# A change to a kernel

A Trainium2 kernel in Tile for eight cores. Each change is traced through the code before it is run; then its result is given, and at the end why.

## The inputs

From the reference program:

~~~python
kernel_name = 'mk_decoder_postln_d1_seqx_r4_ec7d72'
~~~

The reference program's inputs, by name, type and shape, before any split over the cores:

~~~text
x: bfloat16 [16, 256, 512]
ctx_2048: bfloat16 [16, 256, 512]
L0_attn_Wq: bfloat16 [512, 512]
L0_attn_bq: bfloat16 [512]
L0_attn_Bq: bfloat16 [16, 512]
L0_attn_Aq: bfloat16 [512, 16]
L0_attn_Wk: bfloat16 [512, 512]
L0_attn_bk: bfloat16 [512]
L0_attn_Bk: bfloat16 [16, 512]
L0_attn_Ak: bfloat16 [512, 16]
L0_attn_Wv: bfloat16 [512, 512]
L0_attn_bv: bfloat16 [512]
L0_attn_Bv: bfloat16 [16, 512]
L0_attn_Av: bfloat16 [512, 16]
L0_attn_Wo: bfloat16 [512, 512]
L0_attn_bo: bfloat16 [512]
L0_attn_Bo: bfloat16 [16, 512]
L0_attn_Ao: bfloat16 [512, 16]
L0_xattn_Wq: bfloat16 [256, 256]
L0_xattn_bq: bfloat16 [256]
L0_xattn_Wk: bfloat16 [256, 256]
L0_xattn_bk: bfloat16 [256]
L0_xattn_Wv: bfloat16 [256, 256]
L0_xattn_bv: bfloat16 [256]
L0_xattn_Wo: bfloat16 [256, 256]
L0_xattn_bo: bfloat16 [256]
L0_ffn_w_gating: bfloat16 [2, 512, 2048]
L0_ffn_w_linear: bfloat16 [2048, 512]
~~~

## The kernel

This version passes the check below. Parts that the changes do not touch are left out, as marked.

~~~python
from collections import deque
import numpy as np
from concourse import bass, mybir
AF = mybir.ActivationFunctionType
OP = mybir.AluOpType
AX = mybir.AxisListType
F32 = mybir.dt.float32
BF = mybir.dt.bfloat16
FH = mybir.dt.float16
I16 = mybir.dt.int16
I32 = mybir.dt.int32
CORES = ("core_a", "core_b", "hbm")
def input_shard_spec():
    return {
        "x": (CORES, None, None),
        "ctx_2048": (CORES, None, None),
        "L0_ffn_w_gating": (None, None, CORES),
        "L0_ffn_w_linear": (CORES, None),
        **{f"L0_attn_W{n}": (("core_a", "core_b"), "hbm") for n in "qkvo"},
        **{f"L0_attn_A{n}": (("core_a", "core_b"), None) for n in "qkvo"},
        **{f"L0_attn_B{n}": (None, "hbm") for n in "qkvo"},
    }
def _consts():
    c = np.zeros((128, 139), np.float32)
    c[:, 0:128] = np.eye(128)
    for p in range(128):
        if p % 32 == 0:
            c[p, 128] = 1.0
        if p < 64:
            c[p, 129 + p // 32] = 0.5
        c[p, 131 + p // 16] = 1.0
    return c
def kernel(tc, ins, outs):
    nc = tc.nc
    out = outs[0]
    P = 128
    SA_SCALE = 32.0 ** -0.5
    XA_SCALE = 0.25
    RNE_BF = 1.5 * 2.0 ** 27
    RNE_FH = 1.5 * 2.0 ** 30
    RNE_SUB = 1.5 * 2.0 ** 14
    SUB = 2.0 ** -6
    XA_LIMIT = 60.0
    table = nc.inline_tensor(_consts(), name="ktable")
    with tc.sbuf_pool(name="per", bufs=1) as per, \
         tc.sbuf_pool(name="wk", bufs=2) as wk, \
         tc.psum_pool(name="pss", bufs=2) as pss, \
         tc.psum_pool(name="psm", bufs=4) as psm:
        wpool = tc.sbuf_pool(name="mid", bufs=1)
        wt = wpool.__enter__()
        def mtile(shape=(128, 512), dt=F32):
            return psm.tile(list(shape), dt, tag="m", name="m")
        wnat = wt.tile([P, 4, 256], BF, name="wnat")
        anat = [wt.tile([P, 64], BF, name=f"anat{i}") for i in range(2)]
        bnat = [wt.tile([64, 256], BF, name=f"bnat{i}") for i in range(2)]
        warm = wt.tile([P, 1], F32, name="warm")
        nc.vector.memset(warm[:], 0.0)
        for i in range(2):
            nc.vector.memset(anat[i][:], 0.0)
            nc.vector.memset(bnat[i][:], 0.0)
        nc.scalar.activation(warm[:], warm[:], AF.Exp)
        xw = wk.tile([P, 4, 2, 256], BF, tag="big", name="xw", bufs=4)
        brow = wt.tile([8, P], BF, name="brow")
        brow2 = wt.tile([12, P], BF, name="brow2")
        tab = per.tile([P, 139], F32, name="tab")
        xn = wk.tile([P, 4, 512], BF, tag="r2", name="xn", bufs=1)
        ctx = per.tile([P, 4, 512], BF, name="ctx")
        bob = per.tile([P, 512], BF, name="bob")
        fw = wk.tile([P, 3072], BF, tag="big", name="fw", bufs=4)
        def load_w(eng, n):
            eng.dma_start(out=wnat[:, "qkvo".index(n), :], in_=ins["L0_attn_W" + n][:, :])
        def load_a(eng, n):
            i, m = divmod("qkvo".index(n), 2)
            eng.dma_start(out=anat[i][:, 32 * m:32 * m + 16], in_=ins["L0_attn_A" + n][:, :])
        def load_bm(eng, n):
            i, m = divmod("qkvo".index(n), 2)
            eng.dma_start(out=bnat[i][32 * m:32 * m + 16, :], in_=ins["L0_attn_B" + n][:, :])
        def load_x(eng, b):
            eng.dma_start(out=xn[:, 2 * b:2 * b + 2, :], in_=ins["x"][b, :, :].rearrange("(c p) d -> p c d", p=P))
        def load_b(eng, tile, nm, r0, k):
            eng.dma_start(out=tile[r0:r0 + k, :], in_=ins[nm][:].rearrange("(c p) -> c p", p=P))
        nc.scalar.dma_start(out=tab[:], in_=table[:])
# ... lines 83 to 102 left out
        nc.sync.dma_start(out=fw[:, 2048:3072].rearrange("p (c f) -> p c f", c=2),
                          in_=ins["L0_ffn_w_linear"][:, :].rearrange("(c p) f -> p c f", p=P))
        for (nm, r0, k) in (("L0_xattn_bq", 0, 2), ("L0_xattn_bk", 2, 2), ("L0_xattn_bo", 4, 2), ("L0_xattn_bv", 6, 2), ("L0_attn_bv", 8, 4)):
            load_b(nc.sync, brow2, nm, r0, k)
        nc.sync.dma_start(out=bob[:], in_=ins["L0_attn_bo"][:].partition_broadcast(P))
        nc.sync.dma_start(out=ctx[:], in_=ins["ctx_2048"][:, :, :].flatten_outer_dims().rearrange("(c p) d -> p c d", p=P))
        idb = per.tile([P, P], BF, name="idb")
        nc.vector.tensor_copy(idb[:], tab[:, 0:128])
        idh = per.tile([P, P], FH, name="idh")
        nc.vector.tensor_copy(idh[:], tab[:, 0:128])
        sel = per.tile([P, P], BF, name="sel")
        nc.vector.tensor_copy(sel[:], tab[:, 128:129].to_broadcast([P, P]))
        mhalf = per.tile([P, 2], F32, name="mhalf")
        nc.vector.memset(mhalf[:], -0.5)
        nmx = [per.tile([P, 2, 4, 32], BF, name=f"nmx{i}") for i in range(3)]
        for t in nmx:
            nc.vector.memset(t[:], 0.0)
        xv = [per.tile([P, 4, 16, 17], FH, name=f"xv{b}") for b in range(2)]
        va = [wt.tile([P, 2, 16, 33], FH, name=f"sav{b}") for b in range(2)]
        for b in range(2):
            nc.vector.memset(va[b][:, :, :, 32:33], 1.0)
            nc.vector.memset(xv[b][:, :, :, 16:17], 1.0)
        wall = per.tile([P, 8, 3072], BF, name="wall")
        def quant_weights(i):
            if True:
                w = fw[:, i * 1024:(i + 1) * 1024]
                fa = wt.tile([P, 1024], BF, tag="fa", name="fa", bufs=1)
                fb = wt.tile([P, 1024], BF, tag="fb", name="fb", bufs=1)
                nc.vector.tensor_scalar(fa[:].bitcast(I16), w.bitcast(I16), RNE_BF, RNE_BF, OP.add, OP.subtract)
                nc.vector.tensor_scalar(w, w, -SUB, SUB, OP.max, OP.min)
                nc.vector.tensor_scalar(w, w, RNE_SUB, RNE_SUB, OP.add, OP.subtract)
                nc.vector.tensor_scalar(fb[:], fa[:], -SUB, SUB, OP.max, OP.min)
                nc.vector.tensor_tensor(fa[:], fa[:], fb[:], OP.subtract)
                nc.vector.tensor_tensor(w, w, fa[:], OP.add)
        xT = wt.tile([P, 4, 512], BF, name="xT")
        def x_transpose(b):
            for half in range(2):
                pt = mtile([P, 2, 2, P], BF)
                for d2 in range(2):
                    for c in range(2):
                        dc = half * 2 + d2
                        nc.tensor.transpose(pt[:, d2, c, :], xn[:, b * 2 + c, dc * P:(dc + 1) * P], idb[:])
                nc.vector.tensor_copy(xT[:, half * 2:half * 2 + 2, b * 256:(b + 1) * 256], pt[:].rearrange("p a c t -> p a (c t)"))
        bcol = per.tile([P, 8], F32, name="bcol")
        bcol2 = per.tile([P, 12], F32, name="bcol2")
        mine = [wt.tile([P, 2, 2, P], FH, name=f"mine{i}") for i in range(2)]
        allw = [wt.tile([P, 8, 2, 2, P], FH, name=f"allw{i}") for i in range(2)]
        def weT(n, dc, mt=None):
            i, m = divmod("qkvo".index(n), 2)
            return allw[i][:, dc // 2::2, m, dc % 2, :] if mt is None else allw[i][:, 2 * mt + dc // 2, m, dc % 2, :]
        def weff(i):
            pa = mtile([64, P], BF)
            nc.tensor.transpose(pa[:], anat[i][:], idb[:])
            am = wt.tile([64, 2, P], BF, name=f"am{i}")
# ... lines 157 to 167 left out
        xwt = {}
        def xwT(n, cc, mt=None):
            return xwt[n][:, cc, :] if mt is None else xwt[n][:, cc, mt * P:(mt + 1) * P]
        def xweff(n, eng):
            xwt[n] = per.tile([P, 2, 256], BF, name="xwT" + n)
# ... lines 173 to 181 left out
        def gather(dst, src):
            with tc.collective(replica_groups=[list(range(8))], shared_outs=[dst], sems=1) as cc:
                (recv,) = cc.sems
                inc = cc.remote_dma_broadcast_einops(dst, src, remote_sem=recv, repeat="R p f -> S p R f")
                cc.wait_inc(recv, inc, acquire=[dst])
        def layernorm(src, *dsts):
            st = wk.tile([P, 6], F32, tag="st", name="st", bufs=3)
            mv = wk.tile([P, 2], F32, tag="mv", name="mv", bufs=3)
            rs = wk.tile([P, 1], F32, tag="rs", name="rs", bufs=3)
            nc.vector.bn_stats(st[:], src)
            nc.vector.bn_aggr(mv[:], st[:])
            nc.gpsimd.tensor_scalar(rs[:], mv[:, 1:2], 1e-5, 1.0, OP.add, OP.mult)
            nc.gpsimd.tensor_tensor(rs[:], rs[:], mhalf[:, 0:1], OP.pow)
            for d in dsts:
                nc.vector.tensor_scalar(d, src, mv[:, 0:1], rs[:], OP.subtract, OP.mult)
        x1h = [per.tile([P, 2, 512], FH, name=f"x1h_{b}") for b in range(2)]
        x2h = [per.tile([P, 2, 512], FH, name=f"x2h_{b}") for b in range(2)]
        xb = wt.tile([P, 4, 512], FH, name="xb")
        qT = [wt.tile([P, 4, 256], FH, name=f"saq{b}") for b in range(2)]
        kT = [wt.tile([P, 4, 256], FH, name=f"sak{b}") for b in range(2)]
        def sa_qk(b, i, mt2, eng):
            n, t = "qk"[i], (qT, kT)[i][b]
            tok = slice(b * 256, (b + 1) * 256)
            pq = mtile([P, 2, 256])
            for m in range(2):
                mt = mt2 * 2 + m
                for dc in range(4):
                    nc.tensor.matmul(pq[:, m, :], lhsT=weT(n, dc, mt), rhs=xT[:, dc, tok],
                                     start=(dc == 0), stop=(dc == 3), skip_group_check=True)
            if eng == "v":
                nc.vector.tensor_tensor(t[:, mt2 * 2:mt2 * 2 + 2, :], pq[:],
                                        bcol[:, i * 4 + mt2 * 2:i * 4 + mt2 * 2 + 2].unsqueeze(2).to_broadcast([P, 2, 256]), OP.add)
            else:
                for m in range(2):
                    mt = mt2 * 2 + m
                    nc.scalar.activation(t[:, mt, :], pq[:, m, :], AF.Identity, bias=bcol[:, i * 4 + mt:i * 4 + mt + 1])
        def evac(eng, dst, src):
            if eng == "v":
                nc.vector.tensor_copy(dst, src)
            else:
                nc.scalar.copy(dst, src)
        def sa_v(b, kc, eng):
            pv = mtile()
            for dc in range(4):
                nc.tensor.matmul(pv[:].rearrange("p (r o) -> p r o", r=4), lhsT=xT[:, dc, b * 256 + kc * P:b * 256 + (kc + 1) * P], rhs=weT("v", dc),
                                 start=(dc == 0), stop=(dc == 3))
            evac(eng, va[b][:, kc, :, 0:32], pv[:].rearrange("p (h e) -> p h e", e=32))
        def sa_max(i):
            k, j0 = i // 4, i % 4
            b, g = k // 4, k % 4
            ps = [mtile([P, 2, 256]) for _ in range(2)]
            for qc in range(2):
                for jj in range(2):
                    r = slice(32 * (j0 + jj), 32 * (j0 + jj) + 32)
                    nc.tensor.matmul(ps[jj][:, qc, :], lhsT=qT[b][r, g, qc * P:(qc + 1) * P], rhs=kT[b][r, g, :],
                                     start=True, stop=True, skip_group_check=True)
            for jj in range(2):
                nc.vector.tensor_reduce(nmx[k % 3][:, :, j0 + jj, 0], ps[jj][:], axis=AX.X, op=OP.max, negate=True)
        nmT = {}
        def sa_maxT(k):
            pn = mtile([P, 2, P], BF)
            for qc in range(2):
                nc.tensor.transpose(pn[:, qc, :], nmx[k % 3][:, qc, :, :].rearrange("p j g -> p (j g)"), idb[:])
            nmT[k] = wt.tile([P, 256], BF, tag="nmT", name="nmT", bufs=2)
            nc.vector.tensor_copy(nmT[k][:], pn[:].rearrange("p a b -> p (a b)"))
        pTs = {}
        def sa_exp(k, jp):
            b, g = k // 4, k % 4
            ps = pss.tile([P, 2, 2, 256], F32, tag="s", name="s2")
            for kc in range(2):
                for jj in range(2):
                    r = slice(32 * (jp * 2 + jj), 32 * (jp * 2 + jj) + 32)
                    nc.tensor.matmul(ps[:, jj, kc, :], lhsT=kT[b][r, g, kc * P:(kc + 1) * P], rhs=qT[b][r, g, :],
                                     start=True, stop=False, skip_group_check=True)
                for jj in range(2):
                    r = slice(32 * (jp * 2 + jj), 32 * (jp * 2 + jj) + 32)
                    nc.tensor.matmul(ps[:, jj, kc, :], lhsT=sel[r, :], rhs=nmT[k][r, :],
                                     start=False, stop=True, skip_group_check=True)
            pTs[k, jp] = wt.tile([P, 2, 2, 256], BF, tag="sapT", name="sapT", bufs=3)
            nc.scalar.activation(pTs[k, jp][:], ps[:], AF.Exp, scale=SA_SCALE)
        sapo = {}
        at = [wt.tile([P, 2, 512], FH, name=f"at{b}") for b in range(2)]
        def sa_pv(k, jp):
            b, g = k // 4, k % 4
            if jp == 0:
                sapo[k] = mtile([P, 2, 4, 33])
            po, pT = sapo[k], pTs.pop((k, jp))
            for jj in range(2):
                j = jp * 2 + jj
                for qc in range(2):
                    for kc in range(2):
                        nc.tensor.matmul(po[:, qc, j, :], lhsT=pT[:, jj, kc, qc * P:(qc + 1) * P], rhs=va[b][:, kc, g * 4 + j, :],
                                         start=(kc == 0), stop=(kc == 1), skip_group_check=True)
            if jp == 1:
                rec = wk.tile([P, 2, 4, 1], F32, tag="rec", name="rec")
                nc.vector.reciprocal(rec[:], po[:, :, :, 32:33])
                nc.vector.tensor_tensor(at[b][:, :, g * P:(g + 1) * P].rearrange("p q (j e) -> p q j e", e=32), po[:, :, :, 0:32],
                                        rec[:].to_broadcast([P, 2, 4, 32]), OP.mult)
        aT = [wt.tile([P, 4, 256], FH, name=f"aT{b}") for b in range(2)]
        def sa_aT(k):
            b, g = k // 4, k % 4
            pt = mtile([P, 2, P], FH)
            for qc in range(2):
                nc.tensor.transpose(pt[:, qc, :], at[b][:, qc, g * P:(g + 1) * P], idh[:])
            evac("av"[b], aT[b][:, g, :], pt[:].rearrange("p c t -> p (c t)"))
        def sa_out(b, qc):
            py = mtile()
            for dc in range(4):
                nc.tensor.matmul(py[:].rearrange("p (r o) -> p r o", r=4), lhsT=aT[b][:, dc, qc * P:(qc + 1) * P], rhs=weT("o", dc), start=(dc == 0), stop=(dc == 3))
            r2 = wk.tile([P, 512], F32, tag="r3", name="r3")
            nc.vector.tensor_tensor(r2[:], py[:], xb[:, b * 2 + qc, :], OP.add)
            layernorm(r2[:], x1h[b][:, qc, :])
        xk = [per.tile([P, 2, 512], FH, name=f"xk{b}") for b in range(2)]
        def xattn_k(b, mt, eng):
            pk = mtile()
            for cc_ in range(2):
                nc.tensor.matmul(pk[:], lhsT=xwT("k", cc_, mt), rhs=ctx[:, b * 2 + cc_, :], start=(cc_ == 0), stop=(cc_ == 1))
            if eng == "v":
                nc.vector.tensor_scalar(xk[b][:, mt, :], pk[:], bcol2[:, 2 + mt:3 + mt], None, OP.add)
            else:
                nc.scalar.activation(xk[b][:, mt, :], pk[:], AF.Identity, bias=bcol2[:, 2 + mt:3 + mt])
        def xattn_v(b, s2, eng):
            pv = mtile([P, 2, 256])
            for s in range(2):
                sc = s2 * 2 + s
                for cc_ in range(2):
                    nc.tensor.matmul(pv[:, s, :], lhsT=ctx[:, b * 2 + cc_, sc * P:(sc + 1) * P], rhs=xwT("v", cc_),
                                     start=(cc_ == 0), stop=(cc_ == 1), skip_group_check=True)
            evac(eng, xv[b][:, s2 * 2:s2 * 2 + 2, :, 0:16], pv[:].rearrange("p s (h e) -> p s h e", e=16))
        bo2 = per.tile([P, 2], F32, name="bo2")
        xq, xqm, oT, xpT, xpo = {}, {}, {}, {}, {}
        def xattn_q(b):
            xq[b] = wk.tile([P, 2, 512], FH, tag="xq", name="xq")
            oT[b] = wk.tile([P, 4, 256], FH, tag="oT", name="oT", bufs=2)
            for mt in range(2):
                pq = mtile()
                for cc_ in range(2):
                    nc.tensor.matmul(pq[:], lhsT=xwT("q", cc_, mt), rhs=x1h[b][:, cc_, :], start=(cc_ == 0), stop=(cc_ == 1))
                nc.vector.tensor_scalar(xq[b][:, mt, :], pq[:], bcol2[:, mt:mt + 1], None, OP.add)
                if mt == 0:
                    xa_mask(8 * b)
                yield
        def xa_mask(i):
            b, mt, hp = i // 8, i // 4 % 2, i % 4
            xqm[i] = wk.tile([P, 2, 512], FH, tag="xqm", name="xqm", bufs=3)
            for jj in range(2):
                m = 131 + 2 * hp + jj
                nc.vector.tensor_scalar(xqm[i][:, jj, :], xq[b][:, mt, :], tab[:, m:m + 1], None, OP.mult)
        def xa_scores(s):
            i, sc = s // 4, s % 4
            b, mt = i // 8, i // 4 % 2
            if sc == 0:
                xpT[i] = wk.tile([P, 4, 2, 512], BF, tag="big", name="xpT", bufs=4)
            if sc == 1 and i % 8 != 7:
                xa_mask(i + 1)
            ps = pss.tile([P, 2, 512], F32, tag="s", name="s3")
# ... lines 338 to 340 left out
        def xa_pv(s):
            i, t = s // 4, s % 4
            b, mt, hp = i // 8, i // 4 % 2, i % 4
            if hp % 2 == 0 and t == 0:
                xpo[i // 2] = mtile([P, 4, 4, 17])
            po = xpo[i // 2]
            for jj in range(2):
                head = mt * 8 + hp * 2 + jj
                for sc in range(4):
                    nc.tensor.matmul(po[:, t, hp % 2 * 2 + jj, :], lhsT=xpT[i][:, sc, jj, t * P:(t + 1) * P], rhs=xv[b][:, sc, head, :],
                                     start=(sc == 0), stop=(sc == 3), skip_group_check=True)
            if hp % 2 == 1 and t == 3:
                rec = wk.tile([P, 4, 4, 1], F32, tag="recx", name="recx")
                nc.vector.reciprocal(rec[:], po[:, :, :, 16:17])
                c0 = mt * P + (hp // 2) * 64
                nc.vector.tensor_tensor(oT[b][:, :, c0:c0 + 64].rearrange("p t (h e) -> p t h e", e=16),
                                        po[:, :, :, 0:16], rec[:].to_broadcast([P, 4, 4, 16]), OP.mult)
        hmask = per.tile([P, 8], BF, name="hmask")
        nc.gpsimd.tensor_copy(hmask[:], tab[:, 131:139])
        ones16 = per.tile([16, 1], BF, name="ones16")
        nc.gpsimd.memset(ones16[:], 1.0)
        unsafe = [per.tile([1, 1], I32, name=f"unsafe{b}") for b in range(2)]
        def xa_check(b):
            mx = wk.tile([P, 2, 16], BF, tag="cmx", name="cmx", bufs=1)
            for a, src in enumerate((xk[b], xq[b])):
                sq = wk.tile([P, 2, 512], BF, tag="csq", name="csq", bufs=1)
                for mt in range(2):
                    nc.gpsimd.tensor_tensor(sq[:, mt, :], src[:, mt, :], src[:, mt, :], OP.mult)
                yield
                yield
                yield
                ss = mtile([P, 2, 4, 8])
                for mt in range(2):
                    for t in range(4):
                        nc.tensor.matmul(ss[:, mt, t, :], lhsT=sq[:, mt, t * P:(t + 1) * P], rhs=hmask[:], start=True, stop=True, skip_group_check=True)
                nc.vector.tensor_reduce(mx[:, a, :].rearrange("p (m h) -> p m h", m=2), ss[:].rearrange("p m t h -> p m h t"), axis=AX.X, op=OP.max)
                yield
            pt = mtile([16, 2, P], BF)
            for a in range(2):
                nc.tensor.transpose(pt[:, a, :], mx[:, a, :], idb[:])
            m2 = wk.tile([16, 2], F32, tag="cm2", name="cm2", bufs=1)
            nc.vector.tensor_reduce(m2[:], pt[:], axis=AX.X, op=OP.max)
            big = wk.tile([16, 1], BF, tag="cbig", name="cbig", bufs=1)
            nc.vector.tensor_scalar(big[:], m2[:, 0:1], m2[:, 1:2], (XA_LIMIT / XA_SCALE) ** 2, OP.mult, OP.is_gt)
            yield
            cnt = mtile([1, 1])
            nc.tensor.matmul(cnt[:], lhsT=big[:], rhs=ones16[:], start=True, stop=True)
            nc.vector.tensor_copy(unsafe[b][:], cnt[:])
            yield
        def xa_safe(b, late):
            flag = nc.values_load(unsafe[b][0:1, 0:1], min_val=0, max_val=16, skip_runtime_bounds_check_because="a count of 16 zeros and ones")
            with tc.If(flag > 0, preferred_fallthrough_block=False):
                with tc.For_i(0, 8) as i:
                    for mt in range(2):
                        qh = late.tile([P, 512], FH, tag="sfq", name="sfq", bufs=1)
                        nc.vector.tensor_scalar(qh[:], xq[b][:, mt, :], tab[:, bass.ds(i + 131, 1)], None, OP.mult)
                        for t in range(4):
                            ps = mtile()
                            nc.tensor.matmul(ps[:], lhsT=qh[:, t * P:(t + 1) * P], rhs=xk[b][:, mt, :], start=True, stop=True)
                            nm = wk.tile([P, 2], F32, tag="sfm", name="sfm", bufs=1)
                            nc.vector.tensor_reduce(nm[:, 0:1], ps[:], axis=AX.X, op=OP.max, negate=True)
                            nc.vector.tensor_scalar(nm[:, 1:2], nm[:, 0:1], XA_SCALE, None, OP.mult)
                            pr = late.tile([P, 512], BF, tag="sfp", name="sfp", bufs=1)
                            nc.scalar.activation(pr[:], ps[:], AF.Exp, scale=XA_SCALE, bias=nm[:, 1:2])
                            pt = mtile([P, 4, P], BF)
                            for sc in range(4):
                                nc.tensor.transpose(pt[:, sc, :], pr[:, sc * P:(sc + 1) * P], idb[:])
                            pT = late.tile([P, 4, P], BF, tag="sft", name="sft", bufs=1)
                            nc.vector.tensor_copy(pT[:], pt[:])
                            po = mtile([P, 17])
                            for sc in range(4):
                                nc.tensor.matmul(po[:], lhsT=pT[:, sc, :], rhs=xv[b][:, sc, bass.ds(i + mt * 8, 1), :].rearrange("p a e -> p (a e)"),
                                                 start=(sc == 0), stop=(sc == 3))
                            rc = wk.tile([P, 1], F32, tag="sfr", name="sfr", bufs=1)
                            nc.vector.reciprocal(rc[:], po[:, 16:17])
                            nc.vector.tensor_scalar(oT[b][:, t, bass.ds(i * 16 + mt * P, 16)], po[:, 0:16], rc[:], None, OP.mult)
        x2qT = {}
        def xa_tail(b):
            oc_ = wk.tile([P, 2, 512], FH, tag="oc", name="oc", bufs=1)
            for cc_ in range(2):
                pt = mtile([P, 4, P], FH)
                for t in range(4):
                    nc.tensor.transpose(pt[:, t, :], oT[b][:, t, cc_ * P:(cc_ + 1) * P], idh[:])
                nc.vector.tensor_copy(oc_[:, cc_, :], pt[:].rearrange("p a b -> p (a b)"))
                yield
            x2q = wk.tile([P, 2, 512], FH, tag="x2q", name="x2q")
            x2qT[b] = x2q
            for mt in range(2):
                py = mtile()
                for cc_ in range(2):
                    nc.tensor.matmul(py[:], lhsT=xwT("o", cc_, mt), rhs=oc_[:, cc_, :], start=(cc_ == 0), stop=(cc_ == 1))
                r2 = wk.tile([P, 512], F32, tag="r3", name="r3")
                nc.vector.scalar_tensor_tensor(r2[:], py[:], bo2[:, mt:mt + 1], x1h[b][:, mt, :], OP.add, OP.add)
                layernorm(r2[:], x2h[b][:, mt, :])
                nc.vector.tensor_scalar(x2q[:, mt, :].bitcast(I16), x2h[b][:, mt, :].bitcast(I16), RNE_FH, RNE_FH, OP.add, OP.subtract)
                yield
        def x2_transpose(b, late):
            xT2 = late.tile([P, 4, 256], FH, tag="xT2", name="xT2", bufs=2)
            for half in range(2):
                pt = mtile([P, 2, 2, P], FH)
                for d2 in range(2):
                    for c in range(2):
                        dc = half * 2 + d2
                        nc.tensor.transpose(pt[:, d2, c, :], x2qT[b][:, c, dc * P:(dc + 1) * P], idh[:])
                nc.vector.tensor_copy(xT2[:, half * 2:half * 2 + 2, :], pt[:].rearrange("p a c t -> p a (c t)"))
                yield
            x2qT[b] = xT2
        res = per.tile([P, 2, 2, 512], BF, name="res")
# ... lines 449 to 459 left out
        def ffn0_up(late):
            gr = late.tile([P, 16, 256], BF, name="gr")
            f1 = late.tile([P, 16, 256], BF, name="f1")
            for r in range(8):
                for g, dst in ((0, gr), (1, f1)):
                    for pg in ffn_mm(0, r, g):
                        if pg is None:
                            yield
                    nc.vector.tensor_copy(dst[:, r * 2:r * 2 + 2, :], pg[:])
            actq["gr"], actq["f1"] = gr, f1
        def ffn0_act(late):
            gr, f1 = actq["gr"], actq["f1"]
            act = late.tile([P, 16, 256], BF, tag="act", name="act", bufs=2)
            actq[0] = act
            for r in range(4):
                s = slice(r * 4, r * 4 + 4)
                nc.scalar.activation(gr[:, s, :], gr[:, s, :], AF.Gelu_apprx_tanh)
                nc.vector.tensor_tensor(f1[:, s, :], gr[:, s, :], f1[:, s, :], OP.mult)
                nc.vector.tensor_scalar(act[:, s, :].bitcast(I16), f1[:, s, :].bitcast(I16), RNE_BF, RNE_BF, OP.add, OP.subtract)
        def ffn_up(b, c, late):
            if c == 0:
                actq[b] = late.tile([P, 16, 256], BF, tag="act", name="act", bufs=2)
            act = actq[b]
            tok = slice(c * P, (c + 1) * P)
            for r2 in range(4):
                pgs = []
                for g in range(2):
# ... lines 487 to 493 left out
                    if g == 0:
                        ge = late.tile([P, 4, P], BF, tag="ge", name="ge", bufs=2)
                        nc.scalar.activation(ge[:], pg[:], AF.Gelu_apprx_tanh)
                ar = late.tile([P, 4, P], BF, tag="ar", name="ar", bufs=2)
                nc.vector.tensor_tensor(ar[:], pgs[1][:], ge[:], OP.mult)
                nc.vector.tensor_scalar(act[:, r2 * 4:r2 * 4 + 4, tok].bitcast(I16), ar[:].bitcast(I16), RNE_BF, RNE_BF, OP.add, OP.subtract)
        def ffn_down(b, c):
            py = mtile()
            for hc in range(16):
                r, k = hc // 2, hc % 2
                nc.tensor.matmul(py[:], lhsT=actq[b][:, hc, c * P:(c + 1) * P], rhs=wall[:, r, 2048 + k * 512:2048 + (k + 1) * 512],
                                 start=(hc == 0), stop=(hc == 15))
                if hc % 2 == 1:
                    yield
            r2 = wk.tile([P, 512], F32, tag="r3", name="r3")
            nc.vector.tensor_tensor(r2[:], py[:], x2h[b][:, c, :], OP.add)
            layernorm(r2[:], res[:, b, c, :])
        def emit(b, c):
            every = wk.tile([P, 8, 512], BF, tag="big", name="every", bufs=4)
# ... lines 513 to 520 left out
        fillers = deque()
        def fill(n=1):
            while n > 0 and fillers:
                try:
                    next(fillers[0])
                    n -= 1
                except StopIteration:
                    fillers.popleft()
        def each(*calls):
            for f, *a in calls:
                f(*a)
                yield
        def flush():
            while fillers:
                fill(1)
        def flat(t):
            return t.rearrange("p r n d o -> p r (n d o)") if len(t.shape) == 5 else t.rearrange("p n d o -> p (n d o)")
        for i in range(2):
            weff(i)
            gather(flat(allw[i][:]), flat(mine[i][:]))
        pb = mtile([P, 8], BF)
        nc.tensor.transpose(pb[:], brow[:], idb[0:8, 0:8])
        nc.vector.tensor_copy(bcol[:], pb[:])
        x_transpose(0)
        for mt2 in range(2):
            sa_qk(0, 0, mt2, "a")
            sa_qk(0, 1, mt2, "v")
        def small_cols():
            pb2 = mtile([P, 12], BF)
            nc.tensor.transpose(pb2[:], brow2[:], idb[0:12, 0:12])
            nc.vector.tensor_copy(bcol2[:], pb2[:])
            nc.gpsimd.tensor_copy(bvc[:], bcol2[:, 8:12].unsqueeze(2).to_broadcast([P, 4, P]))
            nc.gpsimd.tensor_copy(bvx[:], bcol2[:, 6:8])
        bvc = wt.tile([P, 4, P], FH, name="bvc")
        bvx = wt.tile([P, 2], BF, name="bvx")
        def fold_bv():
            pv = mtile()
            for dc in range(4):
                nc.tensor.matmul(pv[:].rearrange("p (r o) -> p r o", r=4), lhsT=bvc[:, dc, :], rhs=weT("o", dc), start=(dc == 0), stop=(dc == 3))
            bos = wt.tile([P, 512], FH, name="bos")
            nc.vector.tensor_tensor(bos[:], pv[:], bob[:], OP.add)
            for c in range(4):
                nc.gpsimd.tensor_tensor(xb[:, c, :], xn[:, c, :], bos[:], OP.add)
        def fold_xbv():
            pv = mtile([P, 2])
            for mt in range(2):
                for cc_ in range(2):
                    nc.tensor.matmul(pv[:, mt:mt + 1], lhsT=xwT("o", cc_, mt), rhs=bvx[:, cc_:cc_ + 1],
                                     start=(cc_ == 0), stop=(cc_ == 1), skip_group_check=True)
            nc.vector.tensor_tensor(bo2[:], pv[:], bcol2[:, 4:6], OP.add)
        def self_attn(b):
            k0 = 4 * b
            for i in (0, 2, 4):
                sa_max(4 * k0 + i)
                yield
            sa_maxT(k0)
            yield
            for k in range(k0, k0 + 4):
                sa_exp(k, 0)
                yield
                if k > k0:
                    sa_pv(k - 1, 1)
                if 4 * (k - k0) + 6 < 16:
                    sa_max(4 * k + 6)
                yield
                sa_exp(k, 1)
                yield
                sa_pv(k, 0)
                if k > k0:
                    sa_aT(k - 1)
                yield
                if k < k0 + 3:
                    sa_maxT(k + 1)
                    yield
                if 4 * (k - k0) + 8 < 16:
                    sa_max(4 * k + 8)
                    yield
            sa_pv(k0 + 3, 1)
            yield
        def rest(n):
            for _ in range(n):
                yield
        with tc.manual_schedule(engines={mybir.EngineType.PE}):
            fillers.append(each((x_transpose, 1), (xweff, "k", "v"), (xweff, "v", "v"), (small_cols,), (sa_v, 0, 0, "a"), (sa_v, 0, 1, "a"),
                                (xweff, "q", "a"), (xweff, "o", "a"), (fold_bv,), *[(xattn_k, 0, m, "a") for m in range(2)],
                                *[(xattn_v, 0, m, "a") for m in range(2)], (fold_xbv,), (sa_qk, 1, 0, 0, "a"), (sa_qk, 1, 1, 0, "a"),
                                (sa_qk, 1, 0, 1, "a"), (sa_qk, 1, 1, 1, "a"), (sa_v, 1, 0, "a"), (sa_v, 1, 1, "a")))
            for n, _ in enumerate(self_attn(0)):
                if n in (0, 1, 2, 3, 4, 5, 7, 9, 12, 15, 18, 21):
                    fill(1)
                if n in (10, 16, 22):
                    quant_weights((n - 10) // 6)
            gather(wall[:], fw[:])
            fill(1)
            sa_aT(3)
            fill(1)
            for qc in range(2):
                sa_out(0, qc)
            flush()
            fillers.append(self_attn(1))
            fill(4)
            for _ in xattn_q(0):
                fill(1)
            fillers.append(each((sa_aT, 7)))
            fillers.append(rest(1))
            fillers.append(each(*[(sa_out, 1, qc) for qc in range(2)]))
            fillers.append(each(*[(xattn_k, 1, m, "v") for m in range(2)], *[(xattn_v, 1, m, "v") for m in range(2)]))
            fillers.append(xa_check(0))
            fillers.append(xattn_q(1))
            for s in range(32):
                xa_scores(s)
                if s >= 4:
                    xa_pv(s - 4)
                fill(1)
            flush()
            wpool.__exit__(None, None, None)
        with tc.manual_schedule(engines={mybir.EngineType.PE, mybir.EngineType.Activation}):
            with tc.sbuf_pool(name="late", bufs=1, reuse_waits="tile") as late:
                for s in range(32, 36):
                    xa_scores(s)
                    xa_pv(s - 4)
                xa_safe(0, late)
                for s in range(36, 64):
                    xa_scores(s)
                    xa_pv(s - 4)
                    if s == 36:
                        fillers.append(xa_check(1))
                        fillers.append(xa_tail(0))
                        fillers.append(rest(3))
                        fillers.append(x2_transpose(0, late))
                        fillers.append(ffn0_up(late))
                    if s >= 38:
                        fill(1)
                for s in range(60, 64):
                    xa_pv(s)
                flush()
                xa_safe(1, late)
                ffn0_act(late)
                tail = xa_tail(1)
                fillers.append(ffn_down(0, 0))
                fillers.append(ffn_down(0, 1))
                for _ in tail:
                    fill(2)
                fill(6)
                for _ in x2_transpose(1, late):
                    fill(1)
                flush()
                emit(0, 0)
# ... lines 669 to 675 left out
~~~

## The check

Each version is built for the chip and then run in the instruction-level simulator with its race detector on. The run must end, and the outputs must be finite and agree with the reference within bounds. A version can fail by a data race, a semaphore race, a deadlock, NaN or inf, wrong values, a read of memory that it has not written, or a refusal by the build. The simulator fills memory that was never written with NaN and refuses most reads of bytes that still belong to an earlier tile. Tile gives a tile its slot at its first write; tiles of one tag take their slots in the order in which the code first writes them, while other ready work may be reordered; a deadlock over slots is found when the kernel is built. The race detector takes semaphore waits and drains, with what follows from them, as order. Queue order serves between TensorE's matmuls and transposes, except in the row-tile case below; on another engine it does not order a compute instruction's write after an earlier compute instruction's read, whatever the distance. It also counts as data races, when nothing orders them, two engines on one PSUM bank and 32-partition quadrant, reads included; two matmuls from different row tiles of one tiling mode into one bank and quadrant; and two Pool instructions in which different Q7 cores both read or both write the same 16 partitions, the cores being counted from each operand's start partition. A wait on an engine's compute instruction covers its earlier compute instructions. Most reads of SBUF or PSUM bytes last written under another tensor's name are refused, padding included.

## Change 1, to the kernel above

~~~diff
--- before.py
+++ after.py
@@ -21,14 +21,14 @@
         **{f"L0_attn_B{n}": (None, "hbm") for n in "qkvo"},
     }
 def _consts():
-    c = np.zeros((128, 139), np.float32)
+    c = np.zeros((128, 143), np.float32)
     c[:, 0:128] = np.eye(128)
     for p in range(128):
-        if p % 32 == 0:
-            c[p, 128] = 1.0
+        c[p, 128] = 1.0
         if p < 64:
             c[p, 129 + p // 32] = 0.5
         c[p, 131 + p // 16] = 1.0
+        c[p, 139 + p // 32] = 1.0
     return c
 def kernel(tc, ins, outs):
     nc = tc.nc
@@ -40,6 +40,8 @@
     RNE_FH = 1.5 * 2.0 ** 30
     RNE_SUB = 1.5 * 2.0 ** 14
     SUB = 2.0 ** -6
+    SA_SHIFT = 40.0
+    SUM_RANGE = (1e-20, 1e35)
     XA_LIMIT = 60.0
     table = nc.inline_tensor(_consts(), name="ktable")
     with tc.sbuf_pool(name="per", bufs=1) as per, \
@@ -62,7 +64,7 @@
         xw = wk.tile([P, 4, 2, 256], BF, tag="big", name="xw", bufs=4)
         brow = wt.tile([8, P], BF, name="brow")
         brow2 = wt.tile([12, P], BF, name="brow2")
-        tab = per.tile([P, 139], F32, name="tab")
+        tab = per.tile([P, 143], F32, name="tab")
         xn = wk.tile([P, 4, 512], BF, tag="r2", name="xn", bufs=1)
         ctx = per.tile([P, 4, 512], BF, name="ctx")
         bob = per.tile([P, 512], BF, name="bob")
@@ -110,13 +112,12 @@
         nc.vector.tensor_copy(idb[:], tab[:, 0:128])
         idh = per.tile([P, P], FH, name="idh")
         nc.vector.tensor_copy(idh[:], tab[:, 0:128])
-        sel = per.tile([P, P], BF, name="sel")
-        nc.vector.tensor_copy(sel[:], tab[:, 128:129].to_broadcast([P, P]))
+        ones = per.tile([P, 1], BF, name="ones")
+        nc.vector.tensor_copy(ones[:], tab[:, 128:129])
+        shift = per.tile([P, 1], F32, name="shift")
+        nc.vector.memset(shift[:], -SA_SHIFT)
         mhalf = per.tile([P, 2], F32, name="mhalf")
         nc.vector.memset(mhalf[:], -0.5)
-        nmx = [per.tile([P, 2, 4, 32], BF, name=f"nmx{i}") for i in range(3)]
-        for t in nmx:
-            nc.vector.memset(t[:], 0.0)
         xv = [per.tile([P, 4, 16, 17], FH, name=f"xv{b}") for b in range(2)]
         va = [wt.tile([P, 2, 16, 33], FH, name=f"sav{b}") for b in range(2)]
         for b in range(2):
@@ -226,40 +227,25 @@
                 nc.tensor.matmul(pv[:].rearrange("p (r o) -> p r o", r=4), lhsT=xT[:, dc, b * 256 + kc * P:b * 256 + (kc + 1) * P], rhs=weT("v", dc),
                                  start=(dc == 0), stop=(dc == 3))
             evac(eng, va[b][:, kc, :, 0:32], pv[:].rearrange("p (h e) -> p h e", e=32))
-        def sa_max(i):
-            k, j0 = i // 4, i % 4
+        sqm = {}
+        def sa_mask(k):
             b, g = k // 4, k % 4
-            ps = [mtile([P, 2, 256]) for _ in range(2)]
-            for qc in range(2):
-                for jj in range(2):
-                    r = slice(32 * (j0 + jj), 32 * (j0 + jj) + 32)
-                    nc.tensor.matmul(ps[jj][:, qc, :], lhsT=qT[b][r, g, qc * P:(qc + 1) * P], rhs=kT[b][r, g, :],
-                                     start=True, stop=True, skip_group_check=True)
-            for jj in range(2):
-                nc.vector.tensor_reduce(nmx[k % 3][:, :, j0 + jj, 0], ps[jj][:], axis=AX.X, op=OP.max, negate=True)
-        nmT = {}
-        def sa_maxT(k):
-            pn = mtile([P, 2, P], BF)
-            for qc in range(2):
-                nc.tensor.transpose(pn[:, qc, :], nmx[k % 3][:, qc, :, :].rearrange("p j g -> p (j g)"), idb[:])
-            nmT[k] = wt.tile([P, 256], BF, tag="nmT", name="nmT", bufs=2)
-            nc.vector.tensor_copy(nmT[k][:], pn[:].rearrange("p a b -> p (a b)"))
+            sqm[k] = wt.tile([P, 4, 256], FH, tag="sqm", name="sqm", bufs=2)
+            for j in range(4):
+                nc.vector.tensor_scalar(sqm[k][:, j, :], qT[b][:, g, :], tab[:, 139 + j:140 + j], None, OP.mult)
         pTs = {}
         def sa_exp(k, jp):
             b, g = k // 4, k % 4
             ps = pss.tile([P, 2, 2, 256], F32, tag="s", name="s2")
-            for kc in range(2):
-                for jj in range(2):
-                    r = slice(32 * (jp * 2 + jj), 32 * (jp * 2 + jj) + 32)
-                    nc.tensor.matmul(ps[:, jj, kc, :], lhsT=kT[b][r, g, kc * P:(kc + 1) * P], rhs=qT[b][r, g, :],
-                                     start=True, stop=False, skip_group_check=True)
-                for jj in range(2):
-                    r = slice(32 * (jp * 2 + jj), 32 * (jp * 2 + jj) + 32)
-                    nc.tensor.matmul(ps[:, jj, kc, :], lhsT=sel[r, :], rhs=nmT[k][r, :],
-                                     start=False, stop=True, skip_group_check=True)
+            for jj in range(2):
+                for kc in range(2):
+                    nc.tensor.matmul(ps[:, jj, kc, :], lhsT=kT[b][:, g, kc * P:(kc + 1) * P], rhs=sqm[k][:, jp * 2 + jj, :],
+                                     start=True, stop=True, skip_group_check=True)
             pTs[k, jp] = wt.tile([P, 2, 2, 256], BF, tag="sapT", name="sapT", bufs=3)
-            nc.scalar.activation(pTs[k, jp][:], ps[:], AF.Exp, scale=SA_SCALE)
+            nc.scalar.activation(pTs[k, jp][:], ps[:], AF.Exp, scale=SA_SCALE, bias=shift[:])
         sapo = {}
+        rsum = [wt.tile([P, 4, 2, 4, 1], F32, name=f"rsum{b}") for b in range(2)]
+        unsafe = [per.tile([1, 1], I32, name=f"unsafe{i}") for i in range(4)]
         at = [wt.tile([P, 2, 512], FH, name=f"at{b}") for b in range(2)]
         def sa_pv(k, jp):
             b, g = k // 4, k % 4
@@ -273,17 +259,56 @@
                         nc.tensor.matmul(po[:, qc, j, :], lhsT=pT[:, jj, kc, qc * P:(qc + 1) * P], rhs=va[b][:, kc, g * 4 + j, :],
                                          start=(kc == 0), stop=(kc == 1), skip_group_check=True)
             if jp == 1:
-                rec = wk.tile([P, 2, 4, 1], F32, tag="rec", name="rec")
-                nc.vector.reciprocal(rec[:], po[:, :, :, 32:33])
+                rec = rsum[b][:, g, :, :, :]
+                nc.vector.reciprocal(rec, po[:, :, :, 32:33])
                 nc.vector.tensor_tensor(at[b][:, :, g * P:(g + 1) * P].rearrange("p q (j e) -> p q j e", e=32), po[:, :, :, 0:32],
-                                        rec[:].to_broadcast([P, 2, 4, 32]), OP.mult)
+                                        rec.to_broadcast([P, 2, 4, 32]), OP.mult)
         aT = [wt.tile([P, 4, 256], FH, name=f"aT{b}") for b in range(2)]
-        def sa_aT(k):
+        def sa_aT(k, m=None):
             b, g = k // 4, k % 4
-            pt = mtile([P, 2, P], FH)
+            pt = mtile([P, 2, P], FH)[:] if m is None else m[:, 0:P].bitcast(FH).rearrange("p (a c) -> p a c", a=2)
             for qc in range(2):
                 nc.tensor.transpose(pt[:, qc, :], at[b][:, qc, g * P:(g + 1) * P], idh[:])
-            evac("av"[b], aT[b][:, g, :], pt[:].rearrange("p c t -> p (c t)"))
+            evac("av"[b], aT[b][:, g, :], pt.rearrange("p c t -> p (c t)"))
+        def sa_check(b):
+            r = rsum[b][:].rearrange("p g q j e -> p (g q j e)")
+            cl = wk.tile([P, 32], F32, tag="scl", name="scl", bufs=1)
+            nc.vector.tensor_scalar(cl[:], r, 1.0 / SUM_RANGE[1], 1.0 / SUM_RANGE[0], OP.max, OP.min)
+            bad = wk.tile([P, 32], BF, tag="sbad", name="sbad", bufs=1)
+            nc.vector.tensor_tensor(bad[:], cl[:], r, OP.not_equal)
+            yield
+            cnt = mtile([1, 32])
+            nc.tensor.matmul(cnt[:], lhsT=ones[:], rhs=bad[:], start=True, stop=True)
+            nc.vector.tensor_reduce(unsafe[b][:], cnt[:], axis=AX.X, op=OP.max)
+            yield
+        def sa_safe(b):
+            flag = nc.values_load(unsafe[b][0:1, 0:1], min_val=0, max_val=P, skip_runtime_bounds_check_because="a count of 128 zeros and ones")
+            with tc.If(flag > 0, preferred_fallthrough_block=False):
+                m = mtile()
+                ps, pt, po = m[:, 0:256], m[:, 256:384].bitcast(BF).rearrange("p (a c) -> p a c", a=2), m[:, 384:417]
+                with tc.For_i(0, 4) as j:
+                    for g in range(4):
+                        qh = wt.tile([P, 256], FH, tag="ssq", name="ssq", bufs=1)
+                        nc.vector.tensor_scalar(qh[:], qT[b][:, g, :], tab[:, bass.ds(j + 139, 1)], None, OP.mult)
+                        for qc in range(2):
+                            nc.tensor.matmul(ps, lhsT=qh[:, qc * P:(qc + 1) * P], rhs=kT[b][:, g, :], start=True, stop=True)
+                            nm = wk.tile([P, 2], F32, tag="sfm", name="sfm", bufs=1)
+                            nc.vector.tensor_reduce(nm[:, 0:1], ps, axis=AX.X, op=OP.max, negate=True)
+                            nc.vector.tensor_scalar(nm[:, 1:2], nm[:, 0:1], SA_SCALE, None, OP.mult)
+                            pr = wt.tile([P, 256], BF, tag="ssp", name="ssp", bufs=1)
+                            nc.scalar.activation(pr[:], ps, AF.Exp, scale=SA_SCALE, bias=nm[:, 1:2])
+                            for kc in range(2):
+                                nc.tensor.transpose(pt[:, kc, :], pr[:, kc * P:(kc + 1) * P], idb[:])
+                            pT = wt.tile([P, 2, P], BF, tag="sst", name="sst", bufs=1)
+                            nc.vector.tensor_copy(pT[:], pt)
+                            for kc in range(2):
+                                nc.tensor.matmul(po, lhsT=pT[:, kc, :], rhs=va[b][:, kc, bass.ds(j + g * 4, 1), :].rearrange("p a e -> p (a e)"),
+                                                 start=(kc == 0), stop=(kc == 1))
+                            rc = wk.tile([P, 1], F32, tag="sfr", name="sfr", bufs=1)
+                            nc.vector.reciprocal(rc[:], po[:, 32:33])
+                            nc.vector.tensor_scalar(at[b][:, qc, bass.ds(j * 32 + g * P, 32)], po[:, 0:32], rc[:], None, OP.mult)
+                for g in range(4):
+                    sa_aT(4 * b + g, m)
         def sa_out(b, qc):
             py = mtile()
             for dc in range(4):
@@ -359,7 +384,6 @@
         nc.gpsimd.tensor_copy(hmask[:], tab[:, 131:139])
         ones16 = per.tile([16, 1], BF, name="ones16")
         nc.gpsimd.memset(ones16[:], 1.0)
-        unsafe = [per.tile([1, 1], I32, name=f"unsafe{b}") for b in range(2)]
         def xa_check(b):
             mx = wk.tile([P, 2, 16], BF, tag="cmx", name="cmx", bufs=1)
             for a, src in enumerate((xk[b], xq[b])):
@@ -385,45 +409,44 @@
             yield
             cnt = mtile([1, 1])
             nc.tensor.matmul(cnt[:], lhsT=big[:], rhs=ones16[:], start=True, stop=True)
-            nc.vector.tensor_copy(unsafe[b][:], cnt[:])
+            nc.vector.tensor_copy(unsafe[2 + b][:], cnt[:])
             yield
         def xa_safe(b, late):
-            flag = nc.values_load(unsafe[b][0:1, 0:1], min_val=0, max_val=16, skip_runtime_bounds_check_because="a count of 16 zeros and ones")
+            flag = nc.values_load(unsafe[2 + b][0:1, 0:1], min_val=0, max_val=16, skip_runtime_bounds_check_because="a count of 16 zeros and ones")
             with tc.If(flag > 0, preferred_fallthrough_block=False):
+                ps, m = mtile(), mtile()
+                pt, po = m[:, 0:256].bitcast(BF).rearrange("p (a c) -> p a c", a=4), m[:, 256:273]
                 with tc.For_i(0, 8) as i:
                     for mt in range(2):
                         qh = late.tile([P, 512], FH, tag="sfq", name="sfq", bufs=1)
                         nc.vector.tensor_scalar(qh[:], xq[b][:, mt, :], tab[:, bass.ds(i + 131, 1)], None, OP.mult)
                         for t in range(4):
-                            ps = mtile()
                             nc.tensor.matmul(ps[:], lhsT=qh[:, t * P:(t + 1) * P], rhs=xk[b][:, mt, :], start=True, stop=True)
                             nm = wk.tile([P, 2], F32, tag="sfm", name="sfm", bufs=1)
                             nc.vector.tensor_reduce(nm[:, 0:1], ps[:], axis=AX.X, op=OP.max, negate=True)
                             nc.vector.tensor_scalar(nm[:, 1:2], nm[:, 0:1], XA_SCALE, None, OP.mult)
                             pr = late.tile([P, 512], BF, tag="sfp", name="sfp", bufs=1)
                             nc.scalar.activation(pr[:], ps[:], AF.Exp, scale=XA_SCALE, bias=nm[:, 1:2])
-                            pt = mtile([P, 4, P], BF)
                             for sc in range(4):
                                 nc.tensor.transpose(pt[:, sc, :], pr[:, sc * P:(sc + 1) * P], idb[:])
                             pT = late.tile([P, 4, P], BF, tag="sft", name="sft", bufs=1)
-                            nc.vector.tensor_copy(pT[:], pt[:])
-                            po = mtile([P, 17])
+                            nc.vector.tensor_copy(pT[:], pt)
                             for sc in range(4):
-                                nc.tensor.matmul(po[:], lhsT=pT[:, sc, :], rhs=xv[b][:, sc, bass.ds(i + mt * 8, 1), :].rearrange("p a e -> p (a e)"),
+                                nc.tensor.matmul(po, lhsT=pT[:, sc, :], rhs=xv[b][:, sc, bass.ds(i + mt * 8, 1), :].rearrange("p a e -> p (a e)"),
                                                  start=(sc == 0), stop=(sc == 3))
                             rc = wk.tile([P, 1], F32, tag="sfr", name="sfr", bufs=1)
                             nc.vector.reciprocal(rc[:], po[:, 16:17])
                             nc.vector.tensor_scalar(oT[b][:, t, bass.ds(i * 16 + mt * P, 16)], po[:, 0:16], rc[:], None, OP.mult)
         x2qT = {}
-        def xa_tail(b):
-            oc_ = wk.tile([P, 2, 512], FH, tag="oc", name="oc", bufs=1)
+        def xa_tail(b, late):
+            oc_ = late.tile([P, 2, 512], FH, tag="oc", name="oc", bufs=1)
             for cc_ in range(2):
                 pt = mtile([P, 4, P], FH)
                 for t in range(4):
                     nc.tensor.transpose(pt[:, t, :], oT[b][:, t, cc_ * P:(cc_ + 1) * P], idh[:])
                 nc.vector.tensor_copy(oc_[:, cc_, :], pt[:].rearrange("p a b -> p (a b)"))
                 yield
-            x2q = wk.tile([P, 2, 512], FH, tag="x2q", name="x2q")
+            x2q = late.tile([P, 2, 512], FH, tag="x2q", name="x2q")
             x2qT[b] = x2q
             for mt in range(2):
                 py = mtile()
@@ -542,9 +565,8 @@
         nc.tensor.transpose(pb[:], brow[:], idb[0:8, 0:8])
         nc.vector.tensor_copy(bcol[:], pb[:])
         x_transpose(0)
-        for mt2 in range(2):
-            sa_qk(0, 0, mt2, "a")
-            sa_qk(0, 1, mt2, "v")
+        for i in range(2):
+            sa_qk(0, i, 0, "av"[i])
         def small_cols():
             pb2 = mtile([P, 12], BF)
             nc.tensor.transpose(pb2[:], brow2[:], idb[0:12, 0:12])
@@ -569,60 +591,50 @@
                                      start=(cc_ == 0), stop=(cc_ == 1), skip_group_check=True)
             nc.vector.tensor_tensor(bo2[:], pv[:], bcol2[:, 4:6], OP.add)
         def self_attn(b):
-            k0 = 4 * b
-            for i in (0, 2, 4):
-                sa_max(4 * k0 + i)
-                yield
-            sa_maxT(k0)
-            yield
-            for k in range(k0, k0 + 4):
-                sa_exp(k, 0)
-                yield
-                if k > k0:
-                    sa_pv(k - 1, 1)
-                if 4 * (k - k0) + 6 < 16:
-                    sa_max(4 * k + 6)
-                yield
-                sa_exp(k, 1)
-                yield
-                sa_pv(k, 0)
-                if k > k0:
-                    sa_aT(k - 1)
-                yield
-                if k < k0 + 3:
-                    sa_maxT(k + 1)
+            sa_mask(4 * b)
+            for n in range(10):
+                if n < 8:
+                    if n % 2 == 1 and n < 7:
+                        sa_mask(4 * b + n // 2 + 1)
+                    sa_exp(4 * b + n // 2, n % 2)
                     yield
-                if 4 * (k - k0) + 8 < 16:
-                    sa_max(4 * k + 8)
+                if n >= 2:
+                    sa_pv(4 * b + (n - 2) // 2, n % 2)
+                    if n % 2 == 0 and n > 2:
+                        sa_aT(4 * b + (n - 2) // 2 - 1)
                     yield
-            sa_pv(k0 + 3, 1)
+            yield from sa_check(b)
+            sa_aT(4 * b + 3)
             yield
         def rest(n):
             for _ in range(n):
                 yield
         with tc.manual_schedule(engines={mybir.EngineType.PE}):
-            fillers.append(each((x_transpose, 1), (xweff, "k", "v"), (xweff, "v", "v"), (small_cols,), (sa_v, 0, 0, "a"), (sa_v, 0, 1, "a"),
-                                (xweff, "q", "a"), (xweff, "o", "a"), (fold_bv,), *[(xattn_k, 0, m, "a") for m in range(2)],
-                                *[(xattn_v, 0, m, "a") for m in range(2)], (fold_xbv,), (sa_qk, 1, 0, 0, "a"), (sa_qk, 1, 1, 0, "a"),
+            fillers.append(each((sa_qk, 0, 0, 1, "v"), (sa_qk, 0, 1, 1, "v"), (x_transpose, 1), (small_cols,), (sa_v, 0, 0, "v"), (sa_v, 0, 1, "v"),
+                                (xweff, "k", "v"), (xweff, "v", "v"), (xweff, "q", "v"), (xweff, "o", "v"), (fold_bv,),
+                                *[(xattn_k, 0, m, "v") for m in range(2)],
+                                *[(xattn_v, 0, m, "v") for m in range(2)], (fold_xbv,), (sa_qk, 1, 0, 0, "a"), (sa_qk, 1, 1, 0, "a"),
                                 (sa_qk, 1, 0, 1, "a"), (sa_qk, 1, 1, 1, "a"), (sa_v, 1, 0, "a"), (sa_v, 1, 1, "a")))
             for n, _ in enumerate(self_attn(0)):
-                if n in (0, 1, 2, 3, 4, 5, 7, 9, 12, 15, 18, 21):
+                if n == 0:
                     fill(1)
-                if n in (10, 16, 22):
-                    quant_weights((n - 10) // 6)
+                elif n == 1:
+                    fill(5)
+                elif n % 2 == 0 or n > 14:
+                    fill(1)
+                if n in (6, 9, 12):
+                    quant_weights((n - 6) // 3)
             gather(wall[:], fw[:])
-            fill(1)
-            sa_aT(3)
-            fill(1)
+            fill(2)
+            sa_safe(0)
             for qc in range(2):
                 sa_out(0, qc)
             flush()
-            fillers.append(self_attn(1))
-            fill(4)
             for _ in xattn_q(0):
                 fill(1)
-            fillers.append(each((sa_aT, 7)))
+            fillers.append(self_attn(1))
             fillers.append(rest(1))
+            fillers.append(each((sa_safe, 1)))
             fillers.append(each(*[(sa_out, 1, qc) for qc in range(2)]))
             fillers.append(each(*[(xattn_k, 1, m, "v") for m in range(2)], *[(xattn_v, 1, m, "v") for m in range(2)]))
             fillers.append(xa_check(0))
@@ -645,7 +657,7 @@
                     xa_pv(s - 4)
                     if s == 36:
                         fillers.append(xa_check(1))
-                        fillers.append(xa_tail(0))
+                        fillers.append(xa_tail(0, late))
                         fillers.append(rest(3))
                         fillers.append(x2_transpose(0, late))
                         fillers.append(ffn0_up(late))
@@ -656,7 +668,7 @@
                 flush()
                 xa_safe(1, late)
                 ffn0_act(late)
-                tail = xa_tail(1)
+                tail = xa_tail(1, late)
                 fillers.append(ffn_down(0, 0))
                 fillers.append(ffn_down(0, 1))
                 for _ in tail:
~~~

### Trace

1. The diff, in order.
   - `_consts` and `tab` widen from 139 to 143 columns. Column 128 becomes all ones, and 139..142 mark the partition group `p // 32`.
   - `SA_SHIFT` and `SUM_RANGE` are new. `sel` and `nmx` go; `ones` [P,1] BF and `shift` [P,1] F32 come.
   - `sa_max`/`sa_maxT` (tags `m`, `nmT`) give way to `sa_mask` (tag `sqm`, 2 slots).
   - `sa_exp` uses full 128-row matmuls and a bias.
   - `rsum` replaces `rec`; `unsafe` grows to four tiles.
   - `sa_aT` takes an optional bank; `sa_check` and `sa_safe` are new.
   - `xa_check`/`xa_safe` use `unsafe[2 + b]`. The PSUM tiles of `xa_safe` are hoisted out of its loop.
   - `oc` and `x2q` move from `wk` to `late`.
   - `self_attn`, the filler list and the fill counts are rewritten.

2. Mask indices. `tab[:, 139 + j:140 + j]` with j = 0..3 reads columns 139..142 of 143, and `bass.ds(j + 139, 1)` with j up to 3 reads the same. `hmask` still reads 131:139. The DMA of `tab` from `table` has 143 columns on both sides. Row p of column 139+j is 1 only for p in 32j..32j+31, so `sqm[k][:, j, :]` keeps one head's rows. Contracting all 128 partitions with `kT[b][:, g, ...]` gives that head's score exactly. The operands are FH times an fp32 [P,1] scalar, a form the Trainium skill's VectorE page allows.

3. Scores bank. `ps` is [P,2,2,256] F32, 4 KiB, two banks. Index jj picks a 2 KiB bank, kc a half. Each matmul is a complete `start=True, stop=True` group. Does the second half's start spoil the first? The skill's PSUM page says only bits are cleared, not data, and nothing accumulates later, so the first half stands. All four matmuls use the full row range, so no two row tiles meet here.

4. Numbers. The exponent is scale*score - 40. For scores of a few units, a weight is near exp(-40) = 4e-18 and a sum over 256 keys near 1e-15. bf16 and fp32 both hold these. `rec` is about 1e15 and the product with `po` is ordinary again. The accepted sums run from 1e-20 to 1e35. A row leaves the range only if all its scaled scores lie below about -6, or one exceeds about 120, and then the flag is set. The immediates 1e-35 and 1e20 are normal fp32 values. The constant factor cancels in the quotient, since column 32 of `va` is 1.0 and carries the same factor.

5. Who writes before reading? The prologue runs `sa_qk(0, i, 0, ...)` only, so groups 0 and 1 of q and k exist. `sa_mask(0)` and `sa_exp(0, 0)` use g = 0. Yield 0 fills `sa_qk(0,0,1)`. Loop n=1 masks group 1, and yield 1 fills five: `sa_qk(0,1,1)`, `x_transpose(1)`, `small_cols`, `sa_v(0,0)`, `sa_v(0,1)`. The first `sa_pv(0, 0)` comes at n=2, after `va[0]`. The first use of g=2 is `sa_mask(2)` at n=3. Nothing is read early. `fold_bv` (11th) follows `small_cols` and precedes `sa_out(0, ...)`.

6. Fill counts. `self_attn` yields 8 + 8 + 2 + 1 = 19, indices 0..18. Fills are 1 + 5 + 9 + 2 = 17 of 22 entries; `fill(2)` and `flush()` take the other five before `self_attn(1)` is queued. `quant_weights` runs at 6, 9 and 12 with i = 0, 1, 2, so all of `fw` is ready for `gather`. `sa_aT` runs at n = 4, 6, 8 for k = 0, 1, 2, each after `sa_pv(k, 1)` at n = 2k+3, and k = 3 follows the check. In the second stage the fillers total 19+1+1+2+4+10+2 = 39 against 32 fills, and `flush()` finishes them before `wpool` closes.

7. Slots. Could a tag cycle? `sapT` with 3 slots: exp n is emitted before pv n-2, so n, n-1 and n-2 are live: three. `sqm` with 2: group k+1 is masked before `sa_exp(k, 1)`, and its slot's previous owner k-1 was last read earlier. On tag `m` (4) one `sapo`, one `xpo` and a short-lived tile coexist; `sa_safe` adds one and `xa_safe` two. `pss` tiles are freed by the ACT read at once. `xqm[8]` comes in the final flush, behind the last read of 7, with 8 live of 3. No cycle forms.

8. `x2q` drops from two slots to the pool's one. `x2_transpose(0)` reads the first, and it is flushed before `xa_tail(1)` starts. The single slot suffices; `oc` had one already.

9. Space. `wk` loses 2048 + 4096 bytes for `oc` and `x2q`. `mid` gains 4096 for `sqm`, 256 for `rsum` and 1536 for the fallback, and loses 1024. `per` loses over 1.5 KiB. The first phase shrinks on net, and `late` gains 4096 against 6144 freed in `wk`.

10. The check. `bad` is BF with 0 or 1; `ones` [P,1] by `bad` [P,32] gives [1,32] in a fresh bank. `tensor_reduce` max writes int32 [1,1] to SBUF. All four groups of `rsum[b]` are written by n=9, before `sa_check`. An in-range reciprocal passes the clamp unchanged, so not_equal yields 0. The two SBUF inputs both start at partition 0, clear of the quadrant hang.

11. Fallback bank. `m` holds `ps` at 0:256, `pt` at 256:384 (256 BF) and `po` at 384:417 in one bank. Can PE write `ps` for the next qc while VectorE still reads `po`? Different bytes, same bank and quadrant, so a collision by the skill's PSUM page unless ordered. They are slices of one tensor, and Tile serialises same-bank accesses of two engines within a tensor. The transposes into `pt` need `pr`, which needs the ACT read of `ps`; the `po` matmuls need `pT`. Accumulation of `po` over kc has nothing else between. After the loop `sa_aT(..., m)` reuses columns 0:128 as 256 FH, its reads following its own writes.

12. Control flow. `sa_safe(0)` follows `gather(wall)` and the finished `self_attn(0)`. No core's broadcast stands inside a branch. `m` is first written inside `For_i` and used after it; the same address serves every trip. With ordinary scores the flag is 0 and the block is skipped at run time, though it is still built. An If within a PE-only manual schedule is new, and no printed line forbids it.

13. Lines left out: `weff`, `xweff`, part of `xa_scores`, `ffn_mm`, part of `ffn_up` and `emit` cannot be inspected for a use of `tab` column 128 or `sel`.

14. Weighing. No certain fault was found. The riskiest new access is the shared bank `m` in `sa_safe`, closed by the same-tensor bank order and the ACT/VectorE chain; next is the tile first written inside a loop. The unshifted maximum is covered by the constant 40 and the flag. The forecast is a pass, with residual doubt over how the build treats the new If.

Verdict before the run: it passes the check (chance of passing: 73 in 100).

### Result

The version passed the check.

## Why change 1 passed

A near version deadlocked:

~~~text
concourse.bass_interp.DeadlockException: Deadlock detected!
Tile csq_1713 (needed by I-1714, InstTensorTensor from kernel.py::393) is waiting for a slot of tag 'csq' (without tag= or offset=, a tile's tag is its name) of pool 'wk' (bufs=1); all of that tag's slots are held by csq_1650.
Tile m_1339 (needed by I-1324, BassTileConditionalBlock from kernel.py::286) is waiting for a slot of tag 'm' (without tag= or offset=, a tile's tag is its name) of pool 'psm' (bufs=4); only 1 of that tag's slots is held (by m_1308), but this control-flow block can't start until as many are free as its body uses.
[cut]
~~~

From that version to this one (the hunks that bear on the fault; 3 others are left out):

~~~diff
--- before.py
+++ after.py
@@ -265,10 +265,10 @@
                                         rec.to_broadcast([P, 2, 4, 32]), OP.mult)
         aT = [wt.tile([P, 4, 256], FH, name=f"aT{b}") for b in range(2)]
-        def sa_aT(k):
+        def sa_aT(k, m=None):
             b, g = k // 4, k % 4
-            pt = mtile([P, 2, P], FH)
+            pt = mtile([P, 2, P], FH)[:] if m is None else m[:, 0:P].bitcast(FH).rearrange("p (a c) -> p a c", a=2)
             for qc in range(2):
                 nc.tensor.transpose(pt[:, qc, :], at[b][:, qc, g * P:(g + 1) * P], idh[:])
-            evac("av"[b], aT[b][:, g, :], pt[:].rearrange("p c t -> p (c t)"))
+            evac("av"[b], aT[b][:, g, :], pt.rearrange("p c t -> p (c t)"))
         def sa_check(b):
             r = rsum[b][:].rearrange("p g q j e -> p (g q j e)")
@@ -285,4 +285,6 @@
             flag = nc.values_load(unsafe[b][0:1, 0:1], min_val=0, max_val=P, skip_runtime_bounds_check_because="a count of 128 zeros and ones")
             with tc.If(flag > 0, preferred_fallthrough_block=False):
+                m = mtile()
+                ps, pt, po = m[:, 0:256], m[:, 256:384].bitcast(BF).rearrange("p (a c) -> p a c", a=2), m[:, 384:417]
                 with tc.For_i(0, 4) as j:
                     for g in range(4):
@@ -290,19 +292,16 @@
                         nc.vector.tensor_scalar(qh[:], qT[b][:, g, :], tab[:, bass.ds(j + 139, 1)], None, OP.mult)
                         for qc in range(2):
-                            ps = mtile([P, 256])
-                            nc.tensor.matmul(ps[:], lhsT=qh[:, qc * P:(qc + 1) * P], rhs=kT[b][:, g, :], start=True, stop=True)
+                            nc.tensor.matmul(ps, lhsT=qh[:, qc * P:(qc + 1) * P], rhs=kT[b][:, g, :], start=True, stop=True)
                             nm = wk.tile([P, 2], F32, tag="sfm", name="sfm", bufs=1)
-                            nc.vector.tensor_reduce(nm[:, 0:1], ps[:], axis=AX.X, op=OP.max, negate=True)
+                            nc.vector.tensor_reduce(nm[:, 0:1], ps, axis=AX.X, op=OP.max, negate=True)
                             nc.vector.tensor_scalar(nm[:, 1:2], nm[:, 0:1], SA_SCALE, None, OP.mult)
                             pr = wt.tile([P, 256], BF, tag="ssp", name="ssp", bufs=1)
-                            nc.scalar.activation(pr[:], ps[:], AF.Exp, scale=SA_SCALE, bias=nm[:, 1:2])
-                            pt = mtile([P, 2, P], BF)
+                            nc.scalar.activation(pr[:], ps, AF.Exp, scale=SA_SCALE, bias=nm[:, 1:2])
                             for kc in range(2):
                                 nc.tensor.transpose(pt[:, kc, :], pr[:, kc * P:(kc + 1) * P], idb[:])
                             pT = wt.tile([P, 2, P], BF, tag="sst", name="sst", bufs=1)
-                            nc.vector.tensor_copy(pT[:], pt[:])
-                            po = mtile([P, 33])
+                            nc.vector.tensor_copy(pT[:], pt)
                             for kc in range(2):
-                                nc.tensor.matmul(po[:], lhsT=pT[:, kc, :], rhs=va[b][:, kc, bass.ds(j + g * 4, 1), :].rearrange("p a e -> p (a e)"),
+                                nc.tensor.matmul(po, lhsT=pT[:, kc, :], rhs=va[b][:, kc, bass.ds(j + g * 4, 1), :].rearrange("p a e -> p (a e)"),
                                                  start=(kc == 0), stop=(kc == 1))
                             rc = wk.tile([P, 1], F32, tag="sfr", name="sfr", bufs=1)
@@ -310,5 +309,5 @@
                             nc.vector.tensor_scalar(at[b][:, qc, bass.ds(j * 32 + g * P, 32)], po[:, 0:32], rc[:], None, OP.mult)
                 for g in range(4):
-                    sa_aT(4 * b + g)
+                    sa_aT(4 * b + g, m)
         def sa_out(b, qc):
             py = mtile()
~~~

The place that could break is `sa_safe(1)`, a filler inside the `for s in range(32)` loop. The message gives the rule: a control-flow block cannot start until as many slots of a tag are free as its body uses.

Counting fills, `self_attn(1)` takes s = 0 to 18, `rest(1)` takes s = 19, and `sa_safe(1)` comes at s = 20. Just before, `xa_pv(16)` opens `xpo[2]` on tag `m`. Its last matmul and its evacuation come in `xa_pv(23)`, at s = 27, behind the block in the fixed PE order. So one of four `m` slots stays held, likely the `m_1308` of the message.

The near version's body called `mtile()` for `ps`, `pt`, `po` and again in `sa_aT`. With one slot held it still could not start, so it needed all four. `xpo[2]` waits for the block and the block for `xpo[2]`. The refused `I-1324` is the `tc.If` of `sa_safe`; the `csq` wait in `xa_check`, queued later, is likely a consequence.

`m = mtile()` before `tc.For_i`, slices of it, and `sa_aT(4 * b + g, m)` cut the need to one of three free slots. The build found the near cycle, so no program resulted.

On a chip. No chip run of this version is shown, and a pass in the simulator leaves that open.

The trace in hindsight. The forecast was right, but by a partial reason. Step 7 came nearest: it counted that "`sa_safe` adds one and `xa_safe` two" beside an open `xpo`. It did not know that a block is admitted only when its whole need is free, nor place `sa_safe(1)` at s = 20. Step 14 instead ranked the bank order inside `m` as the riskiest point.

Recounted: 19 yields, 17 fills of 22 entries, and 39 yields against 32 fills all hold.

The pass settles step 12's doubt about an If under a PE-only manual schedule, and the unseen lines of step 13 for this check. The fallback's taken arm with out-of-range sums is likely not run, since step 12 expects the flag to be 0 with ordinary scores.

To carry over. When a conditional block is placed among tiles held open across it in a fixed engine order, count the slots of each tag that the tiles first written in its body take against those free at that point, because the block starts only when all of them are free.
